# A change to a kernel

A Trainium2 kernel in raw Bass. Each change is traced through the code before it is run; then its result is given, and at the end why.

## The inputs

From the reference program:

~~~python
kernel_name = 'mk_conv_attn_hybrid_d2_conv_nchw256_a6ef21'
~~~

The reference program's inputs, by name, type and shape:

~~~text
x: float32 [4, 256, 64, 64]
L0_conv_Wq: float32 [256, 256]
L0_conv_bq: float32 [256]
L0_conv_Wk: float32 [256, 256]
L0_conv_bk: float32 [256]
L0_conv_Wv: float32 [256, 256]
L0_conv_bv: float32 [256]
L0_conv_Wo: float32 [256, 256]
L0_conv_bo: float32 [256]
L1_attn_Wp: float32 [128, 256]
L1_attn_bp: float32 [128]
L1_attn_Wg: float32 [1, 128]
L1_ffn_router_w: float32 [8, 256]
L1_ffn_w1: float32 [8, 256, 256]
L1_ffn_b1: float32 [8, 256]
L1_ffn_w2: float32 [8, 256, 256]
L1_ffn_b2: float32 [8, 256]
~~~

## The kernel

This version passes the check below. Parts that the changes do not touch are left out, as marked.

~~~python
import concourse.bass as bass
from concourse import mybir
from contextlib import ExitStack
LAG = {"N": -2, "A": -1, "V": -1, "B": 0, "C": 1, "D": 2, "E": 3, "S": 4}
EVERY = {}
def stage_runs(stage, at, blocks):
    return 0 <= at < blocks and at % EVERY.get(stage, 1) == 0
def stage_count(stage, at, blocks):
    return -(-min(max(at, 0), blocks) // EVERY.get(stage, 1))
class Iteration:
    def __init__(self, base, off, blocks):
        self.base, self.off, self.blocks = base, off, blocks
    def runs(self, stage):
        if self.base is not None:
            return True
        return stage_runs(stage, self.off - LAG[stage], self.blocks)
    def block(self, stage):
        at = self.off - LAG[stage]
        return at if self.base is None else self.base * 2 + at
    def pair(self, stage, back=0):
        at = (self.off - LAG[stage] - back) // 2
        return at if self.base is None else self.base + at
    def parity(self, stage):
        return (self.off - LAG[stage]) % 2
    def before(self):
        return Iteration(self.base, self.off - 1, self.blocks)
    def after(self):
        return Iteration(self.base, self.off + 1, self.blocks)
class Signal:
    def __init__(self, sem, order):
        self.sem, self.order = sem, order.split()
# ... lines 32 to 48 left out
    def wait(self, eng, it, event):
        if it.runs(event[0]):
            eng.wait_ge(self.sem, self.count(it, event))
# ... lines 52 to 55 left out
def hybrid(nc, x, wqT, wkT, wvT, wo, bq, bk, bv, bo, wpT, bp, wg, rwT, w1, b1, w2, b2, out):
# ... lines 57 to 64 left out
    P = 128
    NI, C, H, W = x.shape
    CC = C // P
    HW = H * W
    NT = NI * HW
    ROWS = 8
    BT = ROWS * W
    KT = BT // P
    IB = H // ROWS
    NB = NI * IB
# ... lines 75 to 79 left out
    A = wpT.shape[1]
    E = rwT.shape[1]
    WIN = 64
    SCALE = float(C) ** -0.5
    EPS, TOKEN_EPS = 1e-5, 1e-5
    FAR = 1e30
    CAP = NT + BT
    NJ = 2 * NT // BT + E
# ... lines 88 to 90 left out
    xv = x.rearrange("i (c p) h w -> p c i (h w)", p=P)
    ov = out.rearrange("i (c p) h w -> p c i (h w)", p=P)
    ctx = ExitStack()
    with ctx:
        def sb(name, shape, dt=f32):
            return ctx.enter_context(nc.sbuf_tensor(name, shape, dt))
        def sem(name):
            return ctx.enter_context(nc.semaphore(name))
        def sig(name, order):
            return Signal(sem(name), order)
        residual_v = nc.dram_tensor("residual", [NB, P, KT * C], f32).ap()
        sent = nc.dram_tensor("sent", [ROOM, C + 2], f32).ap()
        blanks = nc.dram_tensor("blanks", [E * BT, C + 2], f32).ap()
# ... lines 104 to 110 stand in the diff
        edge = sb("edge", [P, 1])
        halves = sb("halves", [P, 2, 4])
        expert_ids = sb("expert_ids", [P, E])
        wqk2 = sb("wqk2", [P, 2, CC, C], f32r)
# ... lines 115 to 117 left out
        band_prev = sb("band_prev", [P, P], f32r)
        r_bias = sb("r_bias", [P, CC, 1])
        q_const = sb("q_const", [P, 1])
        o_bias = sb("o_bias", [P, CC, 1])
# ... lines 122 to 128 stand in the diff
        band = sb("band", [P, 2, 2, CC, (ROWS + 2) * W], f32r)
        blank = sb("blank", [P, 1, C])
        b2_all = sb("b2_all", [P, E, C])
        b1_all = sb("b1_all", [P, E, CC])
        places = sb("places", [P, NB * KT])
        XROWS = 3
        raw = sb("raw", [P, XROWS, CC, BT + 2 * W])
# ... lines 136 to 141 left out
        base = sb("base", [P, 1, E])
        base0 = sb("base0", [P, 1, E])
        m_bank = [ctx.enter_context(nc.psum_tensor(f"m_bank{i}", [P, 512], f32)) for i in range(4)]
        s_bank = [ctx.enter_context(nc.psum_tensor(f"s_bank{i}", [P, 512], f32)) for i in range(2)]
        t_bank = ctx.enter_context(nc.psum_tensor("t_bank", [P, 512], f32))
        o_bank = ctx.enter_context(nc.psum_tensor("o_bank", [P, 512], f32))
# ... lines 148 to 153 stand in the diff
        wqk = pb("wqk", [P, CC, C])
        wvo = pb("wvo", [P, CC, C + 2])
        wq_s = pb("wq_s", [P, CC, C])
        wk_s = pb("wk_s", [P, CC, C])
        wv_s = pb("wv_s", [P, CC, C])
        wo_s = pb("wo_s", [P, CC, C])
        bq_s = pb("bq_s", [P, CC, 1])
        bk_s = pb("bk_s", [P, CC, 1])
        bv_s = pb("bv_s", [P, CC, 1])
        bo_s = pb("bo_s", [P, CC, 1])
# ... lines 164 to 176 stand in the diff
        x_seen = [sem(f"x_seen{i}") for i in range(XR)]
        x_done = [sem(f"x_done{i}") for i in range(XR)]
        pool_const = sem("pool_const")
        dve_const = sem("dve_const")
# ... lines 181 to 189 stand in the diff
            img, row, slot = blk // IB, blk % IB, blk % XROWS
            for at, n, r in ((W, BT, row * ROWS), (0, W, (row * ROWS + H - 1) % H),
# ... lines 192 to 197 stand in the diff
                for dst, src in ((wq_s, wqT), (wk_s, wkT), (wv_s, wvT), (wo_s, wo), (wp_s, wpT), (rw_s, rwT)):
                    eng.dma_start(dst[:, :, :], src.rearrange("(c p) n -> p c n", p=P)).then_inc(w_in, 16)
                for dst, src in ((bq_s, bq), (bk_s, bk), (bv_s, bv), (bo_s, bo)):
                    eng.dma_start(dst[:, :, :], src.unsqueeze(2)).then_inc(w_in, 16)
                eng.dma_start(bp_s[:, :], bp).then_inc(w_in, 16)
                eng.dma_start(wg_s[:, :], wg).then_inc(w_in, 16)
# ... lines 204 to 217 stand in the diff
                done = 0
# ... lines 219 to 221 left out
                eng.memset(group[:, :], 0.125).then_inc(pool_const, 1)
                done += 1
                eng.wait_ge(pool_const, done)
                eng.memset(halves[:, :, :], -0.5).then_inc(pool_const, 1)
                done += 1
                eng.wait_ge(pool_const, done)
                eng.memset(ones[:, :], 1.0).then_inc(pool_const, 1)
# ... lines 229 to 248 left out
                eng.affine_select(out=ident[:, :], in_=ident[:, :], compare_op=ALU.not_equal, fill=1.0,
                                  base=0, pattern=[[-1, P]], channel_multiplier=1).then_inc(pool_const, 1)
                done += 1
                eng.wait_ge(pool_const, done)
                gv = group[:, :].rearrange("p (a b) -> p a b", b=8)
                eng.affine_select(out=gv, in_=gv, compare_op=ALU.is_ge, fill=0.0,
                                  base=0, pattern=[[-8, P // 8], [0, 8]], channel_multiplier=1).then_inc(pool_const, 1)
                done += 1
                eng.wait_ge(pool_const, done)
                eng.affine_select(out=earlier[:, :], in_=onesb[:, :], compare_op=ALU.is_gt, fill=0.0,
                                  base=0, pattern=[[1, P]], channel_multiplier=-1).then_inc(pool_const, 1)
                done += 1
                eng.wait_ge(pool_const, done)
                eng.affine_select(out=cur_s[:, :], in_=ones[:, :], compare_op=ALU.is_ge, fill=0.0,
                                  base=0, pattern=[[1, P]], channel_multiplier=-1).then_inc(pool_const, 1)
                done += 1
                eng.wait_ge(pool_const, done)
                eng.affine_select(out=prev_s[:, :], in_=ones[:, :], compare_op=ALU.is_ge, fill=0.0,
                                  base=WIN - 1 - P, pattern=[[-1, P]], channel_multiplier=1).then_inc(pool_const, 1)
# ... lines 268 to 275 left out
                eng.affine_select(out=gv, in_=gv, compare_op=ALU.is_ge, fill=0.0,
                                  base=7, pattern=[[8, P // 8], [0, 8]], channel_multiplier=-1).then_inc(pool_const, 1)
                done += 1
                eng.wait_ge(pool_const, done)
                eng.affine_select(out=cur_s[:, :], in_=cur_s[:, :], compare_op=ALU.is_ge, fill=0.0,
                                  base=WIN - 1, pattern=[[-1, P]], channel_multiplier=1).then_inc(pool_const, 1)
# ... lines 282 to 289 left out
                eng.memset(far[0:W, 3, :], FAR).then_inc(pool_const, 1)
                done += 1
                eng.wait_ge(pool_const, done)
                eng.memset(far[W:P, 0, :], FAR).then_inc(pool_const, 1)
# ... lines 294 to 296 left out
                for two, whole in ((wqk2, wqk), (wvo2, wvo)):
# ... lines 298 to 307 stand in the diff
                eng.wait_ge(dve_const, 1)
                def product(bank, cols, lhs, rhs):
                    for d in range(CC):
                        last = eng.matmul(bank[:, cols], lhs(d), rhs(d), start=(d == 0), stop=(d == CC - 1))
                    return last
                for c in range(CC):
                    cs = slice(c * P, c * P + P)
                    product(m_bank[c], slice(0, C), lambda d: wq_s[:, d, cs], lambda d: wk_s[:, d, :])
                    product(m_bank[c], slice(C, C + 1), lambda d: wk_s[:, d, cs], lambda d: bq_s[:, d, :])
                    product(m_bank[c], slice(C + 1, C + 2), lambda d: wq_s[:, d, cs], lambda d: bk_s[:, d, :])
                    product(m_bank[2 + c], slice(0, C), lambda d: wv_s[:, d, cs], lambda d: wo_s[:, d, :])
# ... lines 319 to 330 stand in the diff
                eng.wait_ge(kept, 1)
# ... lines 332 to 338 left out
                eng.activation(q_const[:, :], s_bank[0][:, 0:1], ACT.Copy, scale=-SCALE).then_inc(folded, 1)
# ... lines 340 to 344 left out
            def _(eng):
                for c in range(CC):
                    last = eng.memset(wvo[:, c, C + 1:C + 2], 0.0)
# ... lines 348 to 406 stand in the diff
                eng.tensor_copy(far2[:, 0:REAL].rearrange("p (a b) -> p a b", b=W), far[:, :, 1:W + 1])
# ... lines 408 to 419 stand in the diff
        sm = lb("sm", [P, 2, NBR])
# ... lines 421 to 428 left out
        TT = 4
        tt = lb("tt", [P, TT, KT, C])
# ... lines 431 to 459 left out
        jvec = lb("jvec", [P, NJ])
# ... lines 461 to 471 stand in the diff
        split_h = sem("split_h")
# ... lines 473 to 483 left out
        orders = [" ".join(j for j in JOBS if bank_of[j] == i) for i in range(4)]
# ... lines 485 to 487 left out
        s_taken = [sig(f"s_taken{i}", f"BS{i} BS{i + 2}") for i in range(2)]
# ... lines 489 to 507 left out
        sum_ready = sig("sum_ready", "DR")
# ... lines 509 to 514 left out
        sum_out = [sem(f"sum_out{i}") for i in range(TT)]
        scattered = [sem(f"scattered{i}") for i in range(2)]
        cleared = sem("cleared")
        def alone(eng, *waits):
            for s, v in waits:
                eng.wait_ge(s, v)
            eng.sem_inc(passed, 1)
        def iterations(eng, body):
            for off in range(-2, NB + 4):
                body(Iteration(None, off, NB))
        def value_slot(blk, j):
            if j == 0 and blk % IB:
                blk, j = blk - 1, VC - 1
            return blk % 2 * VC + j
        def column(ap, at):
            return ap[:, at:at + 1] if isinstance(at, int) else ap[:, bass.ds(at, 1)]
        flat = "p a b -> p (a b)"
        w1l, w2l = w1_s, w2_s
# ... lines 533 to 540 left out
        def lower_parts(eng, e):
            eng.wait_ge(split_h, e + 1)
            eng.tensor_tensor(w1l[:, e, :, :], w1_s[:, e, :, :].bitcast(f32), w1h[:, e, :, :].bitcast(f32),
                              ALU.subtract)
            eng.tensor_tensor(w2l[:, e, :, :], w2_s[:, e, :, :].bitcast(f32), w2h[:, e, :, :].bitcast(f32),
                              ALU.subtract).then_inc(split, 1)
        def blank_rows(eng, rows, number, landed):
            to = rows.rearrange("(p k) c -> p k c", k=KT)
            eng.dma_start(to[:, :, 0:C], blank[:, :, :].broadcast_to([P, KT, C])).then_inc(landed, 16)
            eng.dma_start(to[:, :, C:C + 2], tail_id[:, number, :, :]).then_inc(landed, 16)
        def fill_tail(eng, e):
            row = eng.value_load(tail_i[0:1, e:e + 1], min_val=0, max_val=E * CAP)
            eng.dma_start(sent[bass.ds(row, BT), :].rearrange("(p k) c -> p (k c)", k=KT),
                          blanks[e * BT:(e + 1) * BT, :].rearrange("(p k) c -> p (k c)", k=KT)).then_inc(tails, 16)
        with nc.Block() as block:
# ... lines 556 to 562 stand in the diff
                        halo_ready.wait(eng, two, "Nhalo")
                        xb_ready.wait(eng, it.before(), "Axb")
                        load_rows(eng, two.block("N") + XROWS)
# ... lines 566 to 580 left out
                    if 0 <= e - E < SPARE:
# ... lines 582 to 597 stand in the diff
            @block.tensor
            def _(eng):
                eng.wait_ge(prepared, 1)
# ... lines 601 to 613 left out
                def logits(it, k):
# ... lines 615 to 618 left out
                    s_taken[k % 2].wait_before(eng, it, f"BS{k}")
                    bank = s_bank[k % 2]
# ... lines 621 to 658 left out
                def queries(it, co):
# ... lines 660 to 662 left out
                    bank = begin(it, f"AR{co}")
                    end(exact(bank[:, :], lambda h, c: wqk2[:, h, c, co * P:(co + 1) * P],
                              lambda h, c: band[:, par, h, c, W:W + BT]), f"AR{co}")
                def window(it, k):
# ... lines 667 to 669 left out
                    bank = begin(it, job)
# ... lines 671 to 678 left out
                def gate_product(it):
                    moved(it, "Ctr01")
                    moved(it, "Ctr23")
                    bank = begin(it, "Cproj")
# ... lines 683 to 686 left out
                def gates(it):
                    moved(it, "Cproj")
                    bank = begin(it, "Cgate")
# ... lines 690 to 693 left out
                def router(it):
                    moved(it, "Dtr01")
                    moved(it, "Dtr23")
                    bank = begin(it, "Drouter")
                    for k in range(KT):
                        for cc in range(CC):
                            last = eng.matmul(bank[:, k * E:(k + 1) * E], tnT[:, cc, k * P:(k + 1) * P],
                                              rw_s[:, cc, :], start=(cc == 0), stop=(cc == CC - 1))
                    end(last, "Drouter")
                def positions(it):
                    route.wait(eng, it, "EM")
                    bank = begin(it, "Epos")
                    for k in range(KT):
                        for j in range(k + 1):
                            eng.matmul(bank[:, k * E:(k + 1) * E], (earlier if j == k else onesb)[:, :],
                                       chosen[:, j, :], start=(j == 0), stop=(j == k))
                    for k in range(KT):
                        last = eng.matmul(bank[:, KT * E:KT * E + E], onesb[:, :], chosen[:, k, :],
                                          start=(k == 0), stop=(k == KT - 1))
                    end(last, "Epos")
# ... lines 714 to 720 left out
                def tokens_turned(it, k0):
                    ln2_step.wait(eng, it, "Dtn")
                    transposed(it, f"Dtr{k0}{k0 + 1}",
# ... lines 724 to 729 stand in the diff
                        logits(it, 1)
                    if a:
                        for j in range(0 if it.runs("V") else 1, 2):
# ... lines 733 to 777 left out
                        window(it, 3)
# ... lines 779 to 784 stand in the diff
                eng.wait_ge(prepared, 1)
                eng.wait_ge(cleared, 5)
                def take(it, job, out_, in_=None, func=ACT.Copy, **k):
                    i = bank_of[job]
                    full[i].wait(eng, it, job)
                    src = m_bank[i][:, 0:out_.free_size()] if in_ is None else in_
                    eng.activation(out_, src, func, **k).then_inc(taken[i].sem, 1)
                def upper(it, job, event, out_, in_=None, func=ACT.Copy, **k):
                    i = bank_of[job]
                    full[i].wait(eng, it, job)
                    eng.activation(out_, m_bank[i][:, :] if in_ is None else in_, func, **k).then_inc(high.sem, 1)
                def expo(it, k):
                    s_taken[k % 2].wait(eng, it, f"BS{k}")
                    eng.activation(ex[:, k % 2, :], sm[:, k % 2, :], ACT.Exp,
                                   bias=lowest[:, k:k + 1], scale=-1.0,
# ... lines 800 to 813 left out
                def query_taken(it, co):
                    upper(it, f"AR{co}", f"Ah{co}", rT[:, it.parity("A"), 0, co, :], func=ACT.Identity,
                          bias=r_bias[:, co, :])
# ... lines 817 to 822 left out
                def gated_rows(it):
                    ln1_step.wait(eng, it, "Cms1")
                    wx_ready.wait(eng, it.before(), "Cwx3")
                    for k in range(KT):
                        last = eng.activation(xn1[:, k, 0:C], tt[:, it.block("C") % TT, k, :], ACT.Identity,
                                              bias=mean_rs[:, k:k + 1], scale=rs[:, 0, k:k + 1])
# ... lines 829 to 841 stand in the diff
                        s_full[1].wait(eng, it, "BS3")
# ... lines 843 to 860 left out
                def x_biased(it):
                    par, slot = it.parity("A"), it.block("A") % XROWS
                    for cc in range(CC):
                        last = eng.activation(xb[:, par, cc, :], raw[:, slot, cc, W:W + BT], ACT.Identity,
                                              bias=o_bias[:, cc, :])
# ... lines 866 to 936 left out
            def _(eng):
# ... lines 938 to 982 left out
                        last = eng.tensor_scalar(tn[:, pd, k, 0:C], tt[:, it.block("D") % TT, k, :], mv4[:, 1, k, 0:1],
                                                 rs[:, 1, k:k + 1], ALU.subtract, ALU.mult)
                    done(ln2_step, last)
                def query_bias(it):
                    at_ = it.after()
                    for i in range(2):
                        s_taken[i].wait(eng, at_.before(), f"BS{i + 2}")
                    for j in range(1, VC):
                        taken[bank_of[f"AV{j}"]].wait(eng, at_.before(), f"AV{j}")
                    taken[bank_of["VV0"]].wait(eng, at_.before(), "VV0")
# ... lines 993 to 1018 left out
                def tokens(it, k):
                    rden_ready.wait(eng, it, f"Brd{k}")
                    blk = it.block("B")
                    if k == 0 and blk >= TT:
                        eng.wait_ge(sum_out[blk % TT], blk // TT * 16)
# ... lines 1024 to 1027 left out
                    eng.scalar_tensor_tensor(tt[:, blk % TT, k, :], o_bank[:, 0:C], rden[:, k:k + 1],
                                             xt[:, k, :], ALU.mult, ALU.add).then_inc(t_ready.sem, 1)
# ... lines 1030 to 1060 left out
                    gate_step.wait(eng, it, "Cg1")
                    done(gate_step, eng.reciprocal(gg[:, :], gg[:, :]))
                def best_of(it):
                    i = bank_of["Drouter"]
                    full[i].wait(eng, it, "Drouter")
                    eng.tensor_copy(logit[:, :, :].rearrange(flat), m_bank[i][:, 0:KT * E])\
                       .then_inc(taken[i].sem, 1)
                    alone(eng, (taken[i].sem, taken[i].count(it, "Drouter")))
                    for k in range(KT):
                        last = eng.max(best[:, k, :], logit[:, k, :])
# ... lines 1071 to 1086 left out
                def placed(it):
# ... lines 1088 to 1092 left out
                    eng.tensor_tensor(base[:, 0, :], base[:, 0, :], m_bank[i][:, KT * E:KT * E + E],
                                      ALU.add).then_inc(route.sem, 1)
                    route.wait(eng, it, "Ebase")
                    eng.sem_inc(taken[i].sem, 1)
                def sending(it):
                    pe, blk = it.parity("E"), it.block("E")
# ... lines 1099 to 1117 left out
                    step(it, route, "Eps", eng.tensor_tensor(psum2[:, :, :], p12[:, :, 0:1], p12[:, :, 1:2],
                                                             ALU.add))
                    step(it, route, "Epm", eng.tensor_scalar(psum2[:, :, :], psum2[:, :, :], 1e-12, None,
                                                             ALU.max))
# ... lines 1122 to 1129 stand in the diff
                        t_ready.wait(eng, it.before(), "Bt3")
                        statistics(it, 0)
# ... lines 1132 to 1138 left out
                        variance(it, 0)
                    if b:
# ... lines 1141 to 1149 stand in the diff
                        choices(it)
                    if a:
# ... lines 1152 to 1157 left out
                        sending(it)
                    if b:
# ... lines 1160 to 1170 stand in the diff
                        opened(it)
# ... lines 1172 to 1198 left out
                    if c:
                        taken[bank_of["Cwin3"]].wait(eng, it, "Cwin3")
                        statistics(it, 1)
# ... lines 1202 to 1207 stand in the diff
                    n[0] += 1
# ... lines 1209 to 1229 left out
                eng.reduce_sum(expert_f[:, :], past[:, :, :], AX.X)
                follow(eng.reduce_sum(row_f[:, :], hops[:, :, :], AX.X))
                follow(eng.scalar_tensor_tensor(row_f[:, :], jvec[:, :], float(BT), row_f[:, :], ALU.mult, ALU.add))
# ... lines 1233 to 1239 stand in the diff
                eng.wait_ge(prepared, 1)
                eng.wait_ge(cleared, 5)
                eng.iota(jvec[:, :], pattern=[[1, NJ]], base=0, channel_multiplier=0,
# ... lines 1243 to 1246 left out
                def power(it, n):
                    ln = (ln1_step, ln2_step)[n]
                    ln.wait(eng, it, ("Cve1", "Dve2")[n])
                    eng.tensor_tensor(rs[:, n, :], ve[:, n, :], halves[:, 0, 0:KT], ALU.pow).then_inc(root.sem, 1)
# ... lines 1251 to 1259 left out
                def summed(it):
                    rows = tt[:, it.block("D") % TT, :, :]
                    ln2_step.wait(eng, it, "Dtn")
                    eng.tensor_tensor(rows, rows, tn[:, it.parity("D"), :, 0:C], ALU.add).then_inc(sum_ready.sem, 1)
                def halo_rows(it):
                    blk = it.block("N")
                    slot = blk % XROWS
                    last_band = it
                    waits = [(x_in[slot], blk // XROWS * 48 + 48)]
# ... lines 1269 to 1281 stand in the diff
                    band_high.wait(eng, it.before(), "Nbh")
                    for cc in range(CC):
                        last = eng.tensor_tensor(band[:, par, 1, cc, :], normed[:, cc, :],
                                                 band[:, par, 0, cc, :].bitcast(f32), ALU.subtract)
                    last.then_inc(band_ready.sem, 1)
                def body(it):
# ... lines 1288 to 1293 left out
                    if d:
# ... lines 1295 to 1305 stand in the diff
        loop2 = ExitStack()
        def eb(name, shape, dt=f32):
            return loop2.enter_context(nc.sbuf_tensor(name, shape, dt))
        XIN = 3
        YB = 3
# ... lines 1311 to 1322 left out
        LAG.update(L=-3, X=-2, H=0, Y=1)
# ... lines 1324 to 1346 left out
        with nc.Block() as block:
            @block.sync
            def _(eng):
                eng.wait_ge(spares, 32 * SPARE)
                eng.wait_ge(tails, 16 * E)
                def body(it):
                    if it.runs("L"):
# ... lines 1354 to 1360 left out
                        eng.dma_start(xin[:, slot, :, :].rearrange(flat), rows_of(sent, row))\
                           .then_inc(rows_in[slot], 16)
                tiles_loop(eng, NJ, body)
            @block.gpsimd
            def _(eng):
                def body(it):
                    if it.runs("Y"):
                        slot = it.block("Y") % YB
                        alone(eng, (dest_int.sem, dest_int.count(it, "Yd")),
                              *((y.sem, y.count(it, f"Yt{i}")) for i, y in enumerate(y_taken)))
                        for k in range(KT):
                            eng.indirect_dma_start(
                                answers, bass.IndirectOffsetOnAxis(dest_i[:, slot, k:k + 1], 0),
                                yy[:, slot, k, :], None).then_inc(rows_out[slot], 16)
                tiles_loop(eng, NJ, body)
                for i in range(YB):
                    eng.wait_ge(rows_out[i], 16 * KT * ((NJ - i + YB - 1) // YB))
# ... lines 1378 to 1506 left out
        LAG.update(G=-1, K=0)
        loop3 = ExitStack()
        def cb(name, shape, dt=f32):
            return loop3.enter_context(nc.sbuf_tensor(name, shape, dt))
# ... lines 1511 to 1625 left out
~~~

## The check

Each version is built for the chip and then run in the instruction-level simulator with its race detector on. The run must end, and the outputs must be finite and agree with the reference within bounds. A version can fail by a data race, a semaphore race, a deadlock, NaN or inf, wrong values, a read of memory that it has not written, or a refusal by the build. The simulator fills memory that was never written with NaN and refuses most reads of bytes that still belong to an earlier tile.

## Change 1, to the kernel above

~~~diff
--- before.py
+++ after.py
@@ -104,7 +104,6 @@
         answers = nc.dram_tensor("answers", [2 * NT + 2 * (E + SPARE) * BT, C], f32).ap()
         ident = sb("ident", [P, P])
         group = sb("group", [P, P])
-        ones = sb("ones", [P, P])
         onesb = sb("onesb", [P, P], bf16)
         earlier = sb("earlier", [P, P], bf16)
         far2 = sb("far2", [P, NBR])
@@ -122,7 +121,13 @@
         wp_s = sb("wp_s", [P, CC, A])
         bp_s = sb("bp_s", [P, 1])
         wg_s = sb("wg_s", [P, 1])
-        tab = sb("tab", [P, 6, CC, NB])
+        stats = sb("stats", [P, CC, NB, 6])
+        s_all = sb("s_all", [P, CC, NI])
+        b_all = sb("b_all", [P, CC, NI])
+        mv = sb("mv", [P, CC, 2])
+        g1 = sb("g1", [P, CC])
+        g2 = sb("g2", [P, CC])
+        g3 = sb("g3", [P, CC])
         w1_s = sb("w1_s", [P, E, CC, C], f32r)
         w2_s = sb("w2_s", [P, E, CC, C], f32r)
         rT = sb("rT", [P, 2, 2, CC, BT], f32r)
@@ -148,6 +153,7 @@
         prep = ExitStack()
         def pb(name, shape, dt=f32):
             return prep.enter_context(nc.sbuf_tensor(name, shape, dt))
+        ones = pb("ones", [P, P])
         far = pb("far", [P, 4, PW])
         cur_s = pb("cur_s", [P, P])
         prev_s = pb("prev_s", [P, P])
@@ -164,13 +170,6 @@
         bqb = pb("bqb", [P, CC, P])
         XR = 8
         xs = pb("xs", [P, XR, CC, BT])
-        stats = pb("stats", [P, CC, NB, 6])
-        mv = pb("mv", [P, CC, NI, 2])
-        g1 = pb("g1", [P, CC, NI])
-        g2 = pb("g2", [P, CC, NI])
-        g3 = pb("g3", [P, CC, NI])
-        s_all = pb("s_all", [P, CC, NI])
-        b_all = pb("b_all", [P, CC, NI])
         w_in = sem("w_in")
         x_in = [sem(f"x_in{i}") for i in range(XROWS)]
         w_experts = sem("w_experts")
@@ -181,9 +180,10 @@
         fold = sem("fold")
         folded = sem("folded")
         kept = sem("kept")
-        d0 = sem("d0")
+        scale_step = sem("scale_step")
         g_sum = sem("g_sum")
         roots = sem("roots")
+        scaled_images = sem("scaled_images")
         prepared = sem("prepared")
         passed = sem("passed")
         def load_rows(eng, blk):
@@ -192,6 +192,47 @@
                              (W + BT, W, (row * ROWS + ROWS) % H)):
                 src = xv[:, :, bass.ds(img, 1), bass.ds(r * W, n)]
                 eng.dma_start(raw[:, slot, :, at:at + n], src).then_inc(x_in[slot], 16)
+        AHEAD = 14
+        EARLY = AHEAD - IB - 2
+        def seen_at(img, blk):
+            return img * IB - AHEAD + blk
+        def block_means(eng, img):
+            for c in range(CC):
+                last = eng.bn_aggr(mv[:, c, :], stats[:, c, img * IB:(img + 1) * IB, :].rearrange("p a b -> p (a b)"))
+            last.then_inc(scale_step, 1)
+            eng.wait_ge(scale_step, img * 10 + 1)
+            eng.tensor_copy(g1[:, :], mv[:, :, 0]).then_inc(scale_step, 1)
+        def group_product(eng, img, n):
+            eng.wait_ge(scale_step, img * 10 + (2, 5)[n])
+            eng.matmul(s_bank[1][:, 320 + 32 * n:320 + 32 * n + CC], group[:, :], (g1, g3)[n][:, :],
+                       start=True, stop=True).then_inc(g_sum, 1)
+        def group_spread(eng, img):
+            eng.wait_ge(g_sum, img * 2 + 1)
+            eng.tensor_tensor(g2[:, :], g1[:, :], s_bank[1][:, 320:320 + CC], ALU.subtract).then_inc(scale_step, 1)
+            eng.wait_ge(scale_step, img * 10 + 3)
+            eng.tensor_tensor(g2[:, :], g2[:, :], g2[:, :], ALU.mult).then_inc(scale_step, 1)
+            eng.wait_ge(scale_step, img * 10 + 4)
+            eng.tensor_tensor(g3[:, :], g2[:, :], mv[:, :, 1], ALU.add).then_inc(scale_step, 1)
+        def group_variance(eng, img):
+            eng.wait_ge(g_sum, img * 2 + 2)
+            eng.tensor_scalar(g2[:, :], s_bank[1][:, 352:352 + CC], EPS, None, ALU.add).then_inc(scale_step, 1)
+        def group_root(eng, img, n):
+            eng.wait_ge(scale_step, img * 10 + (6, 9)[n])
+            g = (g2, g3)[n]
+            eng.tensor_tensor(g[:, :], g[:, :], halves[:, 0, 0:CC], ALU.pow).then_inc(roots, 1)
+        def channel_variance(eng, img):
+            eng.wait_ge(roots, img * 2 + 1)
+            eng.tensor_tensor(g3[:, :], g2[:, :], g2[:, :], ALU.mult).then_inc(scale_step, 1)
+            eng.wait_ge(scale_step, img * 10 + 7)
+            eng.tensor_tensor(g3[:, :], g3[:, :], mv[:, :, 1], ALU.mult).then_inc(scale_step, 1)
+            eng.wait_ge(scale_step, img * 10 + 8)
+            eng.tensor_scalar(g3[:, :], g3[:, :], EPS, None, ALU.add).then_inc(scale_step, 1)
+        def image_scales(eng, img):
+            eng.wait_ge(roots, img * 2 + 2)
+            eng.tensor_tensor(s_all[:, :, img], g3[:, :], g2[:, :], ALU.mult).then_inc(scale_step, 1)
+            eng.wait_ge(scale_step, img * 10 + 10)
+            eng.scalar_tensor_tensor(b_all[:, :, img], g1[:, :], -1.0, s_all[:, :, img], ALU.mult, ALU.mult)\
+               .then_inc(scaled_images, 1)
         with nc.Block() as block:
             @block.sync
             def _(eng):
@@ -204,14 +245,11 @@
                 for i in range(XR):
                     eng.dma_start(xs[:, i, :, :], xv[:, :, i // IB, i % IB * BT:(i % IB + 1) * BT])\
                        .then_inc(x_seen[i], 16)
-                if NI > 1:
-                    with eng.Fori(1, NI) as img:
-                        for i in range(XR):
-                            eng.wait_ge(x_done[i], img)
-                            eng.dma_start(xs[:, i, :, :],
-                                          xv[:, :, bass.ds(img, 1), i * BT:(i + 1) * BT])\
-                               .then_inc(x_seen[i], 16)
-                for blk in range(XROWS):
+                load_rows(eng, 0)
+                for i in range(EARLY):
+                    eng.wait_ge(x_done[i], 1)
+                    eng.dma_start(xs[:, i, :, :], xv[:, :, 1, i * BT:(i + 1) * BT]).then_inc(x_seen[i], 16)
+                for blk in range(1, XROWS):
                     load_rows(eng, blk)
             @block.gpsimd
             def _(eng):
@@ -298,10 +336,8 @@
                     last = eng.tensor_tensor(two[:, 1, :, :], whole[:, :, :], two[:, 0, :, :].bitcast(f32),
                                              ALU.subtract)
                 last.then_inc(folded, 1)
-                eng.wait_ge(d0, 6)
-                eng.tensor_tensor(g2[:, :, :], g2[:, :, :], halves[:, :, 0:NI], ALU.pow).then_inc(roots, 1)
-                eng.wait_ge(d0, 9)
-                eng.tensor_tensor(g3[:, :, :], g3[:, :, :], halves[:, :, 0:NI], ALU.pow).then_inc(roots, 1)
+                for n in range(2):
+                    group_root(eng, 0, n)
             @block.tensor
             def _(eng):
                 eng.wait_ge(w_in, 16 * 12)
@@ -319,12 +355,8 @@
                     product(m_bank[2 + c], slice(C, C + 1), lambda d: wo_s[:, d, cs], lambda d: bv_s[:, d, :])
                 product(s_bank[0], slice(0, 1), lambda d: bqb[:, d, :], lambda d: bk_s[:, d, :]).then_inc(fold, 1)
                 eng.wait_ge(pool_const, 22)
-                eng.wait_ge(d0, 2)
-                eng.matmul(s_bank[1][:, 0:CC * NI], group[:, :], g1[:, :, :].rearrange("p a b -> p (a b)"),
-                           start=True, stop=True).then_inc(g_sum, 1)
-                eng.wait_ge(d0, 5)
-                eng.matmul(s_bank[1][:, 32:32 + CC * NI], group[:, :], g3[:, :, :].rearrange("p a b -> p (a b)"),
-                           start=True, stop=True).then_inc(g_sum, 1)
+                for n in range(2):
+                    group_product(eng, 0, n)
             @block.scalar
             def _(eng):
                 eng.wait_ge(w_in, 16 * 12)
@@ -348,59 +380,6 @@
                 last.then_inc(kept, 1)
                 eng.wait_ge(w_in, 16 * 12)
                 eng.tensor_copy(bqb[:, :, :], bq_s[:, :, :].broadcast_to([P, CC, P])).then_inc(dve_const, 1)
-                for i in range(XR):
-                    eng.wait_ge(x_seen[i], 16)
-                    for c in range(CC):
-                        last = eng.bn_stats(stats[:, c, i, :], xs[:, i, c, :])
-                    last.then_inc(x_done[i], 1)
-                if NI > 1:
-                    with eng.Fori(1, NI) as img:
-                        for i in range(XR):
-                            eng.wait_ge(x_seen[i], img * 16 + 16)
-                            for c in range(CC):
-                                last = eng.bn_stats(stats[:, c, bass.ds(img * IB + i, 1), :], xs[:, i, c, :])
-                            last.then_inc(x_done[i], 1)
-                eng.wait_ge(x_done[XR - 1], NI)
-                for c in range(CC):
-                    for i in range(NI):
-                        last = eng.bn_aggr(mv[:, c, i, :], stats[:, c, i * IB:(i + 1) * IB, :].rearrange("p a b -> p (a b)"))
-                last.then_inc(d0, 1)
-                eng.wait_ge(d0, 1)
-                eng.tensor_copy(g1[:, :, :], mv[:, :, :, 0]).then_inc(d0, 1)
-                eng.wait_ge(g_sum, 1)
-                gm = s_bank[1][:, 0:CC * NI].rearrange("p (a b) -> p a b", a=CC)
-                gv = s_bank[1][:, 32:32 + CC * NI].rearrange("p (a b) -> p a b", a=CC)
-                eng.tensor_tensor(g2[:, :, :], g1[:, :, :], gm, ALU.subtract).then_inc(d0, 1)
-                eng.wait_ge(d0, 3)
-                eng.tensor_tensor(g2[:, :, :], g2[:, :, :], g2[:, :, :], ALU.mult).then_inc(d0, 1)
-                eng.wait_ge(d0, 4)
-                eng.tensor_tensor(g3[:, :, :], g2[:, :, :], mv[:, :, :, 1], ALU.add).then_inc(d0, 1)
-                eng.wait_ge(g_sum, 2)
-                eng.tensor_scalar(g2[:, :, :], gv, EPS, None, ALU.add).then_inc(d0, 1)
-                eng.wait_ge(roots, 1)
-                eng.tensor_tensor(g3[:, :, :], g2[:, :, :], g2[:, :, :], ALU.mult).then_inc(d0, 1)
-                eng.wait_ge(d0, 7)
-                eng.tensor_tensor(g3[:, :, :], g3[:, :, :], mv[:, :, :, 1], ALU.mult).then_inc(d0, 1)
-                eng.wait_ge(d0, 8)
-                eng.tensor_scalar(g3[:, :, :], g3[:, :, :], EPS, None, ALU.add).then_inc(d0, 1)
-                eng.wait_ge(roots, 2)
-                eng.tensor_tensor(s_all[:, :, :], g3[:, :, :], g2[:, :, :], ALU.mult).then_inc(d0, 1)
-                eng.wait_ge(d0, 10)
-                eng.scalar_tensor_tensor(b_all[:, :, :], g1[:, :, :], -1.0, s_all[:, :, :], ALU.mult, ALU.mult).then_inc(d0, 1)
-                eng.wait_ge(d0, 11)
-                for c in range(CC):
-                    for kind in range(3):
-                        for half, src in ((0, s_all), (1, b_all)):
-                            last = eng.tensor_copy(
-                                tab[:, 2 * kind + half, c, :].rearrange("p (i b) -> p i b", b=IB),
-                                src[:, c, :].unsqueeze(2).broadcast_to([P, NI, IB]))
-                last.then_inc(d0, 1)
-                eng.wait_ge(d0, 12)
-                tv = tab[:, :, :, :].rearrange("p k c (i b) -> p k c i b", b=IB)
-                for k in range(2):
-                    for c in range(CC):
-                        eng.memset(tv[:, 2 + k, c, :, 0], 0.0)
-                        eng.memset(tv[:, 4 + k, c, :, IB - 1], 0.0)
                 eng.wait_ge(pool_const, 22)
                 eng.tensor_copy(band_cur[:, :], cur_s[:, :])
                 eng.tensor_copy(band_prev[:, :], prev_s[:, :])
@@ -408,12 +387,30 @@
                 eng.tensor_copy(far2[:, REAL:REAL + 4], far[:, :, 0])
                 eng.tensor_copy(far2[:, REAL + 4:NBR], far[:, :, PW - 1])
                 eng.tensor_reduce(edge[:, :], far[:, :, 0:PW:PW - 1], AX.XY, ALU.min)
+                eng.tensor_scalar(base[:, 0, :], base0[:, 0, :], float(CAP), None, ALU.mult)
+                for i in range(XR + EARLY):
+                    eng.wait_ge(x_seen[i % XR], i // XR * 16 + 16)
+                    for c in range(CC):
+                        last = eng.bn_stats(stats[:, c, i, :], xs[:, i % XR, c, :])
+                    last.then_inc(x_done[i % XR], 1)
+                    if i == XR - 1:
+                        eng.wait_ge(x_done[i], 1)
+                        block_means(eng, 0)
+                group_spread(eng, 0)
+                group_variance(eng, 0)
+                channel_variance(eng, 0)
+                image_scales(eng, 0)
                 eng.wait_ge(folded, 3)
-                eng.tensor_scalar(base[:, 0, :], base0[:, 0, :], float(CAP), None, ALU.mult).then_inc(prepared, 1)
+                eng.wait_ge(scaled_images, 1)
+                eng.sem_inc(prepared, 1)
         prep.close()
         loop1 = ExitStack()
         def lb(name, shape, dt=f32):
             return loop1.enter_context(nc.sbuf_tensor(name, shape, dt))
+        xs1 = lb("xs1", [P, 2, CC, BT])
+        xs1_in = [sem(f"xs1_in{i}") for i in range(2)]
+        xs1_done = [sem(f"xs1_done{i}") for i in range(2)]
+        SEEN = [(img, blk) for img in range(1, NI) for blk in range(IB) if seen_at(img, blk) >= -2]
         normed = lb("normed", [P, CC, (ROWS + 2) * W])
         xb = lb("xb", [P, 2, CC, BT])
         vv = lb("vv", [P, 2 * VC, C + 2])
@@ -461,11 +458,11 @@
         count = lb("count", [P, E])
         counti = lb("counti", [P, E], i32)
         tiles_of = lb("tiles_of", [P, E])
-        upto = lb("upto", [P, E, E])
+        upto = normed[:, 0, NJ * E:NJ * E + E * E].rearrange("p (a b) -> p a b", b=E)
         ends = lb("ends", [P, E])
-        past = lb("past", [P, NJ, E])
+        past = normed[:, 0, 0:NJ * E].rearrange("p (a b) -> p a b", b=E)
         hop = lb("hop", [P, E])
-        hops = lb("hops", [P, NJ, E])
+        hops = normed[:, 1, 0:NJ * E].rearrange("p (a b) -> p a b", b=E)
         row_f = lb("row_f", [P, NJ])
         tables = sem("tables")
         split = sem("split")
@@ -556,7 +553,18 @@
             @block.sync
             def _(eng):
                 eng.wait_ge(prepared, 1)
+                def store_rows(it):
+                    blk = it.block("D")
+                    sum_ready.wait(eng, it, "DR")
+                    eng.dma_start(residual_v[bass.ds(blk, 1), :, :], tt[:, blk % TT, :, :].rearrange(flat))\
+                       .then_inc(sum_out[blk % TT], 16)
                 def body(it):
+                    for n, (img, blk) in enumerate(SEEN):
+                        if it.off == max(seen_at(img, blk) - 1, -2):
+                            if n >= 2:
+                                eng.wait_ge(xs1_done[n % 2], n // 2)
+                            eng.dma_start(xs1[:, n % 2, :, :], xv[:, :, img, blk * BT:(blk + 1) * BT])\
+                               .then_inc(xs1_in[n % 2], 16)
                     two = it.before().before()
                     if two.runs("N") and two.block("N") + XROWS < NB:
                         main_ready.wait(eng, two, "Nmain")
@@ -582,16 +590,14 @@
                         at_ = E * CAP + (e - E) * BT
                         blank_rows(eng, sent[at_:at_ + BT, :], e, spares)
                     prior = it.before()
-                    if prior.runs("D"):
-                        blk = prior.block("D")
-                        sum_ready.wait(eng, prior, "DR")
-                        eng.dma_start(residual_v[bass.ds(blk, 1), :, :], tt[:, blk % TT, :, :].rearrange(flat))\
-                           .then_inc(sum_out[blk % TT], 16)
+                    if prior.runs("D") and prior.block("D") < NB - 1:
+                        store_rows(prior)
                 iterations(eng, body)
                 eng.wait_ge(tables, 1)
                 eng.wait_ge(blanked, 32 * E)
                 for e in range(E // 2):
                     fill_tail(eng, e)
+                store_rows(Iteration(None, NB - 1 + LAG["D"], NB))
                 for i in range(TT):
                     eng.wait_ge(sum_out[i], 16 * (NB // TT))
                 eng.wait_ge(w_late, 32)
@@ -724,6 +730,15 @@
                                lambda k, cc: tn[:, it.parity("D"), k, cc * P:(cc + 1) * P], k0, False)
                 def body(it):
                     a, b, c, d, e = (it.runs(s) for s in "ABCDE")
+                    if it.off > NB:
+                        if d:
+                            tokens_turned(it, 0)
+                            tokens_turned(it, 2)
+                        if e:
+                            positions(it)
+                        if d:
+                            router(it)
+                        return
                     if b:
                         x_turned(it, 0)
                         logits(it, 0)
@@ -779,6 +794,10 @@
                     if b:
                         weigh(it, 2)
                         weigh(it, 3)
+                    for n in range(2):
+                        if (it.off + 6 - n) % IB == 0 and 0 < (it.off + 6 - n) // IB < NI:
+                            s_taken[1].wait(eng, it, "BS3")
+                            group_product(eng, (it.off + 6 - n) // IB, n)
                 iterations(eng, body)
             @block.scalar
             def _(eng):
@@ -829,13 +848,15 @@
                     last.then_inc(xn1_ready.sem, 1)
                 def main_rows(it):
                     blk = it.block("N")
-                    slot = blk % XROWS
+                    slot, img = blk % XROWS, blk // IB
                     eng.wait_ge(x_in[slot], blk // XROWS * 48 + 48)
+                    if blk % IB == 0:
+                        eng.wait_ge(scaled_images, img + 1)
                     band_ready.wait(eng, it, "Abl")
                     for cc in range(CC):
                         last = eng.activation(
                             normed[:, cc, W:W + BT], raw[:, slot, cc, W:W + BT], ACT.Identity,
-                            bias=column(tab[:, 1, cc, :], blk), scale=column(tab[:, 0, cc, :], blk))
+                            bias=b_all[:, cc, img:img + 1], scale=s_all[:, cc, img:img + 1])
                     last.then_inc(main_ready.sem, 1)
                 def band_upper(it):
                     if it.runs("B"):
@@ -1122,8 +1143,24 @@
                     step(it, route, "Epi", eng.reciprocal(psum2[:, :, :], psum2[:, :, :]))
                     done(route, eng.tensor_tensor(mix[:, bass.ds(blk * KT, KT), :], p12[:, :, :],
                                                   psum2[:, :, :].broadcast_to([P, KT, 2]), ALU.mult))
+                def x_seen_blocks(it):
+                    for n, (img, blk) in enumerate(SEEN):
+                        if it.off == seen_at(img, blk):
+                            eng.wait_ge(xs1_in[n % 2], n // 2 * 16 + 16)
+                            for c in range(CC):
+                                last = eng.bn_stats(stats[:, c, img * IB + blk, :], xs1[:, n % 2, c, :])
+                            last.then_inc(xs1_done[n % 2], 1)
+                            if blk == IB - 1:
+                                eng.wait_ge(xs1_done[n % 2], n // 2 + 1)
+                def image_of(it, back):
+                    at_ = it.off + back
+                    return at_ // IB if at_ % IB == 0 and 0 < at_ // IB < NI else None
                 def body(it):
                     a, b, c, d, e = (it.runs(s) for s in "ABCDE")
+                    if image_of(it, 5):
+                        group_spread(eng, image_of(it, 5))
+                    if image_of(it, 4):
+                        group_variance(eng, image_of(it, 4))
                     if b:
                         mask(it, 0)
                     if c:
@@ -1141,9 +1178,6 @@
                         mask(it, 1)
                     if d:
                         scaled(it)
-                    if it.off == NB + 1:
-                        for x in range(0, 2):
-                            lower_parts(eng, x)
                     if c:
                         mean_scaled(it)
                     if e:
@@ -1160,11 +1194,12 @@
                         sum_turned(it, 1)
                         tokens(it, 0)
                         mask(it, 3)
+                    if it.off == NB + 1:
+                        for x in range(0, 2):
+                            lower_parts(eng, x)
                     if d:
                         best_of(it)
-                    if it.off == NB + 1:
-                        for x in range(2, 4):
-                            lower_parts(eng, x)
+                    x_seen_blocks(it)
                     if b:
                         sum_turned(it, 2)
                     if c:
@@ -1202,6 +1237,12 @@
                         aggregates(it, 1)
                     if b:
                         tokens(it, 3)
+                    if image_of(it, 4):
+                        channel_variance(eng, image_of(it, 4))
+                    if image_of(it, 3):
+                        image_scales(eng, image_of(it, 3))
+                    if image_of(it, 6):
+                        block_means(eng, image_of(it, 6))
                 iterations(eng, body)
                 n = [0]
                 def follow(ins):
@@ -1233,7 +1274,7 @@
                 follow(eng.tensor_scalar(expert_f[:, :], expert_f[:, :], float(E - 1), None, ALU.min))
                 eng.tensor_copy(expert_i[:, :], expert_f[:, :])
                 follow(eng.tensor_copy(row_i[:, :], row_f[:, :]))
-                for e in range(4, E):
+                for e in range(2, E):
                     lower_parts(eng, e)
             @block.gpsimd
             def _(eng):
@@ -1269,13 +1310,17 @@
                     if last_band.runs("A"):
                         waits.append((band_ready.sem, band_ready.count(last_band, "Abl")))
                     alone(eng, *waits)
-                    for kind, at_ in ((0, 0), (2, W + BT)):
+                    img = blk // IB
+                    if blk % IB == 0:
+                        eng.wait_ge(scaled_images, img + 1)
+                    for border, at_ in ((0, 0), (IB - 1, W + BT)):
                         for cc in range(CC):
-                            last = eng.tensor_scalar(
-                                normed[:, cc, at_:at_ + W], raw[:, slot, cc, at_:at_ + W],
-                                column(tab[:, 2 + kind, cc, :], blk),
-                                column(tab[:, 3 + kind, cc, :], blk),
-                                ALU.mult, ALU.add)
+                            if blk % IB == border:
+                                last = eng.memset(normed[:, cc, at_:at_ + W], 0.0)
+                            else:
+                                last = eng.tensor_scalar(normed[:, cc, at_:at_ + W], raw[:, slot, cc, at_:at_ + W],
+                                                         s_all[:, cc, img:img + 1], b_all[:, cc, img:img + 1],
+                                                         ALU.mult, ALU.add)
                     last.then_inc(halo_ready.sem, 1)
                 def band_lower(it):
                     par = it.parity("A")
@@ -1295,11 +1340,17 @@
                         power(it, 1)
                     if c:
                         power(it, 0)
+                    for i in range(2):
+                        at_ = it.off + 4 - i
+                        if at_ % IB == 0 and 0 < at_ // IB < NI:
+                            group_root(eng, at_ // IB, i)
                     if d:
-                        summed(it)
+                        if it.block("D") < NB - 1:
+                            summed(it)
                     if n:
                         halo_rows(it)
                 iterations(eng, body)
+                summed(Iteration(None, NB - 1 + LAG["D"], NB))
                 for i in range(2):
                     eng.wait_ge(scattered[i], 32 * KT * (NB // 2))
         loop1.close()
~~~

### Trace

1. The hunks, in order.
- `ones` moves to the prep stack. `tab` goes. `stats`, `s_all`, `b_all`, `mv`, `g1` to `g3` become persistent, and the last four are per image.
- `d0` becomes `scale_step`; `scaled_images` is new.
- New helpers work on s_bank[1] columns 320 and 352.
- Sync prep loads image 0 and `EARLY` blocks instead of all images.
- Pool, PE and Vector prep make the scales of image 0 only. `base` is computed earlier, and `prepared` is raised by `sem_inc`.
- loop1 gains `xs1` with four semaphores. `upto`, `past` and `hops` become views of `normed`.
- Sync loads xs1 blocks and stores the last residual after the tails.
- PE gets a short tail body and group products. Scalar `main_rows` reads `s_all`/`b_all`.
- Vector gets statistics calls and moved `lower_parts`. Pool gets `group_root`, halo memsets and a late `summed`.

2. Sizes. PE writes `band[..., W:W + BT]` into a 512-column bank and W is 64 by `far[0:W]`/`far[W:P]`, so BT=512 and KT=4. The removed stats loop filled IB blocks with XR=8, so IB=8. `halves[:, :, 0:NI]` limits NI to 4; NI=4 is taken for the counts. AHEAD=14 gives EARLY=4.

3. Are all statistics written? Prep covers i=0..11, which is image 0 and blocks 0..3 of image 1. `SEEN` for image 1 needs -6+blk >= -2, so blk 4..7 at offs -2..1. Images 2 and 3 follow at 2..9 and 10..17. Twenty entries, one per off, none missing. In prep the wait for i=8 is x_seen[0] >= 32, met by the sync DMA issued after x_done[0] >= 1. It closes.

4. xs1 slots. Entries n=0 and 1 load at off -2 without a wait. Entry n=2 loads at off -1 after xs1_done[0] >= 1, raised by Vector at off -2. Entry 19 loads at off 16 after xs1_done[1] >= 9, from n=17 at off 15. The Vector wait `n // 2 * 16 + 16` is the full DMA count for a slot with one transfer in flight, as the Trainium skill on DMA asks. Sync waits only on Vector's previous off, so no cycle appears.

5. The ten steps per image. block_means raises 1 and 2, group_spread 3, 4, 5, group_variance 6, channel_variance 7, 8, 9, image_scales 10. The products wait for 2 and 5, the roots for 6 and 9, and `scaled_images` ends the image. Image 1:
- off 2: Vector ends with block_means, then PE ends with product 0 (scale_step 12).
- off 3: Vector starts with group_spread (g_sum 3), PE ends with product 1 (15).
- off 4: Vector starts with group_variance (g_sum 4), Pool does root 0 (16), Vector ends with channel_variance (roots 3).
- off 5: Pool does root 1 (19), Vector ends with image_scales (roots 4).
The first readers of image 1 are halo and main rows of block 8, with N = off+2, so off 6, after `scaled_images` >= 2. Image 3 runs at offs 18 to 21 for block 24 at off 22. Each wait points at an earlier place in the schedule.

6. Are the shared small buffers safe? g1 is rewritten at off 10, and PE's read was observed through g_sum. g2 and g3 pass to Pool and back through scale_step and roots. mv is read and rewritten by Vector only, and each dependent read has a semaphore wait before it. The PSUM reads have one PSUM input each, and Pool's pow has only SBUF operands. These close.

7. s_bank[1]. Can the product disturb logits? PE first waits `s_taken[1].wait(eng, it, "BS3")`, so the bank's last logits have been read. `far2` has NBR=264 columns (256 plus 8) and the masks share that width, so columns 320 and 352 lie beyond the logits. start=True clears written-bits only, and no logits group is open.

8. Can Vector's read of column 320 meet PE's next write? At off 3 PE runs x_turned(0), logits 0, logits 1. Logits 1 waits for BS3 of off 2, which is already met, and no printed wait makes it follow group_spread. The bytes differ, but the Trainium skill on PSUM says that a TensorE write and a VectorE read of one bank and quadrant at the same time collide. In time, g_sum releases a two-column read at the head of Vector's body, while PE has the transposes and all of logits 0 to run first. Overlap is unlikely but not excluded by the printed lines; other waits of `logits` stand in left-out lines. The same holds for column 352 at off 4. This stays open.

9. Prep end. `base` now reads `base0` after pool_const 22 rather than folded 3. Whether base0's writer is within the 22 is in left-out lines. `sem_inc(prepared)` follows a wait on scaled_images, raised by Vector's last compute instruction in a strict FIFO queue, so the copies before it are finished. folded 3 is still awaited.

10. `ones` in prep: its printed uses are the memset and affine_selects, all in prep. Any later use would be in a left-out line.

11. Views of `normed`. Each row has 640 words. `NJ = 2 * NT // BT + E` is 64+8=72 with E=8; past takes 576 words and upto 64, exactly 640. hops takes 576 of row 1. The printed uses come after the loop. normed's last use is band 31, whose products have passed through PE and Vector by then. No conflict follows.

12. Halo. Block 8k memsets the upper row and block 8k+7 the lower one, the same zeros that `tab` gave. The wait on the previous band stays in `alone`. Later blocks of an image follow the block that waited for scaled_images on the same queue.

13. Tail. For off > NB only D and E can run on PE and Vector: 33 has both, 34 has E. PE issues Dtr, Epos, Drouter; Vector runs scaled, choices, sending, then best_of, an order that agrees. The bank order comes from left-out JOBS lines. `lower_parts` 0..1 and 2..7 still raise split eight times in order. The late `summed` uses block 31, tt slot 3, tn parity 1, rewritten by none. `store_rows` waits for DR, and the sum_out wait comes after it. No cycle.

14. Space. loop1 gains 8192 bytes for xs1 and returns 4608+256; persistent space shrinks by some hundred bytes. Net growth is near 3 KiB, and the total cannot be formed.

15. Weighing. Counts, slots and schedule agree throughout. The riskiest access is Vector's read of s_bank[1] column 320 beside logits 1; `eng.wait_ge(g_sum, img * 2 + 1)` orders it after its producer, and PE's transposes and logits 0 separate it from the next write in time only. A bank conflict is the leading risk, then space and base0. The forecast is a pass, with moderate confidence.

Verdict before the run: it passes the check (chance of passing: 60 in 100).

### Result

The version failed with a data race.

~~~text
PsumBankConflict: PSUM bank conflict (core 0): DVE READ(s_bank1) and the earlier PE WRITE(s_bank1) both use PSUM bank 5, partitions 0-31, and nothing orders them: the earlier instruction is PE instruction #409 and engine DVE is only synchronized with PE instructions through #393.
Prior Instruction I-1231 :  PE Matmult out=[dt.float32@s_bank1_set:[[512, 128], [1, 256]]] in=[dt.float32r@band_set+3328:[[5120, 128], [1, 256]], dt.float32r@rT_set+3712:[[4096, 128], [1, 128]]] start_tensor_calc=False stop_tensor_calc=True tile_size=(128, 128) tile_position=(0, 0)  update:S[s_full1]++1
Current Instruction I-10037 : DVE TensorTensor wait:S[g_sum]>=3 out=[dt.float32@g2_set:[[2, 128], [1, 2]]] in=[dt.float32@g1_set:[[2, 128], [1, 2]], dt.float32@s_bank1_set+320:[[512, 128], [1, 2]]] op=AluOpType.subtract  update:S[scale_step]++1
~~~

## Trying a fix

Step 8 left this open: DVE's `g_sum` >= 3 read of s_bank1 column 320 is unordered against PE #409, a logits write; DVE has seen PE only through #393. PE must await the read's `scale_step` count, likewise for column 352.

~~~diff
--- before.py
+++ after.py
@@ -743,4 +743,8 @@
                         x_turned(it, 0)
                         logits(it, 0)
+                        for n in range(2):
+                            at_ = it.off + 5 - n
+                            if at_ % IB == 0 and 0 < at_ // IB < NI:
+                                eng.wait_ge(scale_step, at_ // IB * 10 + (3, 6)[n])
                         logits(it, 1)
                     if a:
~~~

For image 1, PE waits for `scale_step` 13 at off 3 and 16 at off 4 before `logits(it, 1)`. Those counts come from the two PSUM reads, at the head of Vector's body, whose products ended PE's previous body. The new risk is a deadlock at off 4, if Vector's off 3 tail needed a later PE job; the printed waits show none. Hidden faults after off 3, in `s_all` or the tail, remain possible. Chance of passing: 77 in 100.

The patched version passed the check.

The run confirms that with the two waits the whole schedule builds, ends and passes the check; it was not run on a chip. The patch cures the fault: at offs 3, 4, 11, 12, 19 and 20 `logits(it, 1)` now follows Vector's read. The wait for column 352 was not tested alone. Much of the PE and Vector bodies is left out, so that no deadlock follows rests on this run.

## Why change 1 failed

The Trainium skill's PSUM page says that a TensorE write and a VectorE read of one bank and quadrant at once raise PSUM_COLLISION, and tells authors to guard by bank and quadrant, so disjoint columns do not help. Before the change the loop held no group product: Vector's reads came in prep, before `prepared`, which PE awaits. Whether these two overlap on a chip is not run.

The trace in hindsight. Step 8 reached the exact pair and off and left it open: "Overlap is unlikely but not excluded by the printed lines". Its false step was to weigh likely timing where an order is needed, although it had just found that the BS3 wait "is already met", so that wait cannot cover the new read.

"The same holds for column 352" is right that no order is printed there either, but the timing argument is weaker. Product 1 waits for scale_step 15, raised in `group_spread` at the head of Vector's off 3, while `group_variance` stands at the head of off 4, so Vector may still have part of its off 3 body to run and PE may be ahead.

Step 15 saw that at best time separates the read from the next write, yet forecast a pass. The message names PE's write as the earlier instruction, so it does not bear out the guess of steps 8 and 15 that the read comes first. Step 7 showed only that the bank's earlier reader was done.

To carry over. When two engines access one PSUM bank and quadrant, find the waits that order their accesses, in either direction; disjoint columns and likely timing do not supply that order.
